# Two-layer graph attention network with gated and routed expert layers

A Trainium2 kernel in raw Bass, and a series of changes to it. Each change is traced through the code, then its result is given.

The kernel processes 2048 nodes in four chunks of 512: layer 0 is four-head attention followed by eight gated experts, and layer 1 is attention with one value block followed by routed hidden layers. The sync and gpsimd queues load weights and adjacency rows. The tensor engine transposes, projects and attends into eight PSUM banks, and the scalar engine copies each bank out. The vector engine normalises, gates and merges, while gpsimd splits values for heads 1 to 3 and adds outputs into `x`. Everything is ordered by hand: the tensor engine raises `full[b]` when bank b is filled, the scalar engine raises an `ev` semaphore when it has emptied the bank, and `Count` tallies both so that `use` waits for the value that frees the bank.

## The inputs

The reference program's inputs, by name, type and shape:

~~~text
x: float32 [2048, 128]
adj: int32 [2048, 2048]
L0_gnn_W: float32 [128, 128]
L0_gnn_b: float32 [128]
L0_gnn_a: float32 [4, 64]
L0_ffn_Wg: float32 [8, 128]
L0_ffn_bg: float32 [8]
L0_ffn_W1: float32 [8, 512, 128]
L0_ffn_b1: float32 [8, 512]
L0_ffn_W2: float32 [8, 128, 512]
L0_ffn_b2: float32 [8, 128]
L1_gnn_W: float32 [128, 128]
L1_gnn_a: float32 [64, 1]
L1_ffn_route_id: int32 [64]
L1_ffn_Wi: float32 [256, 128]
L1_ffn_bi: float32 [256]
L1_ffn_Wr: float32 [2, 16, 256, 256]
L1_ffn_br: float32 [2, 16, 256]
L1_ffn_Ws: float32 [2, 1, 256, 256]
L1_ffn_bs: float32 [2, 1, 256]
L1_ffn_Wo: float32 [128, 256]
L1_ffn_bo: float32 [128]
~~~

## The kernel

This version passes the check below. Parts that the changes do not touch are left out, as marked.

~~~python
from contextlib import ExitStack
import numpy as np
import concourse.bass as bass
from concourse import mybir
ALU = mybir.AluOpType
ACT = mybir.ActivationFunctionType
F32 = mybir.dt.float32
BF16 = mybir.dt.bfloat16
I32 = mybir.dt.int32
AX_X = mybir.AxisListType.X
RMAX = bass.bass_isa.ReduceOp.max
P = 128
N = 2048
T = N // P
CT = 4
C = T // CT
CW = CT * P
H = 4
DH = P // H
V1 = DH + 1
PARTS = 3
VW = PARTS * V1
QT = 4
Q = T // QT
E0 = 8
HC = 4
E1 = 16
HID = 256
KC = HID // P
L = 2
GRP = 32
GT = P // GRP
EPS = 1e-5
SLOPE = 0.2
BIG = 2.0 ** 40
SHIFT = 60.0
LIFT = 15.0
NEG = -3.0e38
XC = P + 2 * H
XM = XC + 1
class Count:
    def __init__(self):
        self.n, self.off, self.bank = {}, {}, {}
    def event(self, name, by=1):
        self.n[name] = self.n.get(name, 0) + by
        return self.at(name)
    def at(self, name):
        return self.off.get(name, 0) + self.n.get(name, 0)
    def fill(self, b, name):
        self.event(name)
        self.bank[b] = (name, self.n[name])
    def freed(self, b):
        name, n = self.bank[b]
        return name, self.off.get(name, 0) + n
    def enter(self, i, first, per):
        self.at_entry = dict(self.n), dict(self.off), dict(self.bank)
        for name, by in per.items():
            self.off[name] = (i - first) * by + self.off.get(name, 0)
    def leave(self, turns, per):
        n0, off0, bank0 = self.at_entry
        made = {name: n - n0.get(name, 0) for name, n in self.n.items() if n != n0.get(name, 0)}
        assert made == per, (made, per)
        for b, (name, n) in self.bank.items():
            assert bank0.get(b) in ((name, n), (name, n - per.get(name, 0))), (b, name)
        for name, by in per.items():
            self.off[name] = (turns - 1) * by + off0.get(name, 0)
def gnn_moe_stack(nc, a, out):
    with ExitStack() as ctx:
        def sb(name, shape, dt=F32):
            return ctx.enter_context(nc.sbuf_tensor(name, shape, dt))
        def sem(name):
            return ctx.enter_context(nc.semaphore(name))
        maskT = sb("maskT", [P, T, N], BF16)
        x = sb("x", [P, T, P])
        hT = sb("hT", [P, N])
        hTc = sb("hTc", [P, CW])
        xn = sb("xn", [P, CT, P])
        odiv = sb("odiv", [P, CT, P])
        sbc = sb("sbc", [P, H, CW])
        att = sb("att", [P, CT * 2 * VW])
# ... lines 81 to 86 left out
        uf = maskT[:, :, N - 4 * H * V1:N].bitcast(F32).rearrange("p t (h b v) -> p t h b v", h=H, b=2)
        whx0 = arena[:, 8192:8192 + T * XC].rearrange("p (t k) -> p t k", t=T)
        w1 = arena[:, 8192:10240].rearrange("p (s e f) -> p s e f", s=2, e=2)
        w2 = arena[:, 10240:12288].rearrange("p (s e c d) -> p s e c d", s=2, e=2, c=HC)
# ... lines 91 to 94 left out
        def in_arena(parts, *dims):
            n = int(np.prod(dims))
            at[0] += n
            return arena[0:parts, at[0] - n:at[0]]
# ... lines 99 to 172 left out
        bank = [ctx.enter_context(nc.psum_tensor(f"bank{b}", [P, 512], F32)) for b in range(8)]
# ... lines 174 to 195 left out
        s_split = sem("gpsimd_split_step_done")
        s_u = sem("values_ready")
        s_above = sem("scaled_logits_ready")
        s_g = sem("indicator_above_ready")
# ... lines 200 to 203 left out
        s_gex = sem("gate_exp_ready")
        s_comb = sem("combine_weights_ready")
        s_acc = sem("weighted_output_added")
        s_step = sem("product_step_done")
        s_prob = sem("probability_tile_ready")
        s_prob0 = sem("chunk0_probability_tile_ready")
        s_probf = sem("probability_quad_used")
        s_wc = sem("shared_weights_summed")
        s_ohx = sem("onehot_chunk_ready")
        s_out = sem("output_stored")
        ev = {name: sem(what) for name, what in (
            ("ext", "score_weights_ready"), ("mask", "mask_half_row_ready"), ("hTc", "chunk_transposed"),
            ("proj", "projected_half_chunk_ready"), ("rows", "source_row_ready"), ("att", "attention_sums_ready"),
            ("sc", "gate_scores_ready"), ("combT", "combine_weights_transposed"), ("hid", "hidden_block_ready"),
            ("y", "weighted_output_ready"), ("htt", "hidden_tile_ready"),
            ("bound", "weight_norms_ready"))}
        NW = 4 + 2 * H + 2
        NW2 = 6
        NW1 = 7
        NC = 8
        ROWS = (range(6, 8), range(8, 10), range(10, 13), range(13, T))
        HB = (2, 3, 6, 7)
        BANK3 = 2 * C + C * E0
        BANK5 = C * (E0 // 2 + 1)
        FFN_Y = C * (E0 + 1)
        block = ctx.enter_context(nc.Block())
        def more(ap, n):
            return ap.unsqueeze(len(ap.shape)).to_broadcast([*ap.shape, n])
        def split(engine, h, then):
            f = uf[:, :, h, :, :]
            for b in range(2):
                engine.tensor_tensor(uf[:, :, h, b, 0:DH], whx0[:, :, h * DH:(h + 1) * DH],
                                     more(bd[:, :, h, b], DH), ALU.mult)
            then(engine.tensor_copy(uf[:, :, h, :, DH], bd[:, :, h, :]))
            then(engine.tensor_copy(u6[:, :, h, :, 0, :], f))
            then(engine.tensor_tensor(f, f, u6[:, :, h, :, 0, :], ALU.subtract))
            then(engine.tensor_copy(u6[:, :, h, :, 1, :], f))
            if h:
                engine.wait_ge(s_u, h)
            engine.tensor_tensor(u6[:, :, h, :, 2, :], f, u6[:, :, h, :, 1, :], ALU.subtract).then_inc(s_u, 1)
        @block.sync
        def _(sp):
            xin = a["x"].rearrange("(t p) d -> p t d", p=P)
            for c in range(C):
                sp.dma_start(x[:, c * CT:(c + 1) * CT, :], xin[:, c * CT:(c + 1) * CT, :]).then_inc(s_x[c], 16)
            sp.wait_ge(s_const, NC)
            with nc.allow_non_contiguous_dma(reason="small vectors"):
                for s in range(2):
                    sp.dma_start(wnat[s], a[f"gW{s}"]).then_inc(s_w, 16)
                    sp.dma_start(wxs[s][:, 0:P], a[f"gWT{s}"]).then_inc(s_w, 16)
                for h in range(H):
                    for s in range(2):
                        src = a["ga0"][h:h + 1, :] if s == 0 else a["ga1"]
                        sp.dma_start(asel[s][h * DH:(h + 1) * DH, h:2 * H:H],
                                     src.rearrange("o (k d) -> (o d) k", k=2)).then_inc(s_w, 16)
                sp.dma_start(bcol[:, :], a["gb0"].rearrange("o k -> k o")).then_inc(s_w, 16)
            sp.dma_start(brow, a["gb0"].to_broadcast([P, P])).then_inc(s_w, 16)
            sp.dma_start(wgT[:, :], a["wgT"]).then_inc(s_w2, 16)
            sp.dma_start(bg[:, :], a["bg"]).then_inc(s_w2, 16)
            sp.dma_start(b1[:, :, :], a["b1"]).then_inc(s_w2, 16)
            sp.dma_start(b2[:, :], a["b2"]).then_inc(s_w2, 16)
            sp.dma_start(route[:, :], a["route"]).then_inc(s_w2, 16)
            sp.dma_start(route16[:, :], a["route"].to_broadcast([E1, N // GRP])).then_inc(s_w2, 16)
            sp.wait_ge(s_u, H)
            sp.wait_ge(s_arg, 2)
            def load_pair(c, h, wait):
                if wait:
                    sp.wait_ge(full[5], c * (H + 1) + (h if h >= 2 else h - 1))
                e = slice(2 * h, 2 * h + 2)
                sp.dma_start(w1[:, h % 2, :, :], a["w1T"][:, e, :]).then_inc(s_wp[h % 2], 16)
                sp.dma_start(w2[:, h % 2, :, :, :], a["w2T"][:, e, :, :]).then_inc(s_wp[h % 2], 16)
            for h in range(H):
                load_pair(0, h, h >= 2)
            with sp.Fori(1, C) as c:
                for h in range(H):
                    load_pair(c, h, True)
# ... lines 280 to 287 left out
            def select(pair, wait):
                for r in range(2):
                    for l in range(L):
                        for g in range(GT):
# ... lines 292 to 299 left out
                            sp.dma_start(wsel[:, s, :, :].rearrange("p k n -> p (k n)").unsqueeze(1),
                                         a["wrT"][:, l, bass.ds(e, 1), :]).then_inc(s_sel[s], 16)
            sp.wait_ge(s_u, H + C)
            sp.wait_ge(s_exp, 2 + C)
            select(0, False)
# ... lines 305 to 307 left out
        def _(pool):
            nc.gpsimd.memset(ident[:, :], 0.0).then_inc(s_pool, 1)
            for m in (asel[0], asel[1]):
                nc.gpsimd.memset(m[:, :], 0.0).then_inc(s_const, 1)
            nc.gpsimd.memset(ones[:, :], 1.0).then_inc(s_const, 1)
            for i, v in enumerate((SHIFT, SLOPE * SHIFT, -SHIFT, -SLOPE * SHIFT)):
                last = nc.gpsimd.memset(consts[:, i:i + 1], v)
            last.then_inc(s_const, 1)
            nc.gpsimd.iota(first_i[:, :], pattern=[[-1, E0]], base=E0, channel_multiplier=0).then_inc(s_pool, 1)
            nc.gpsimd.iota(chan_i[:, :], pattern=[[0, 1]], base=0, channel_multiplier=1).then_inc(s_pool, 1)
            pool.wait_ge(s_pool, 3)
            nc.gpsimd.affine_select(out=ident[:, :], in_=ident[:, :], compare_op=ALU.not_equal, fill=1.0,
                                    base=0, pattern=[[-1, P]], channel_multiplier=1).then_inc(s_pool, 1)
            nc.gpsimd.tensor_copy(first_w[:, :], first_i[:, :]).then_inc(s_const, 1)
            nc.gpsimd.tensor_copy(chan[:, :], chan_i[:, :]).then_inc(s_const, 1)
            pool.wait_ge(s_pool, 4)
            nc.gpsimd.tensor_copy(identb[:, :], ident[:, :]).then_inc(s_const, 1)
            nc.gpsimd.memset(pmax[:, :], 0.0).then_inc(s_const, 1)
            def load_rows(r):
                if r >= 4:
                    pool.wait_ge(full[7], r - 3 + (0 if r < 8 else 2 if r < 12 else 3))
                pool.dma_start(adj[:, r % 4, :], a["adj"][r * P:(r + 1) * P, :]).then_inc(s_adj[r % 4], 16)
            for r in range(8):
                load_rows(r)
            pool.wait_ge(s_w, 16 * NW)
            for c in range(C):
                pool.wait_ge(s_xn, c + 1)
                xi = x[:, c * CT:(c + 1) * CT, :]
                nc.gpsimd.tensor_tensor(xi, xi, brow.unsqueeze(1).to_broadcast([P, CT, P]),
                                        ALU.add).then_inc(s_xb, 1)
            pool.wait_ge(s_pm, 1)
            nc.gpsimd.partition_all_reduce(gmax[:, :], pmax[:, :], P, RMAX).then_inc(s_gm, 1)
            pool.wait_ge(s_exp, 1)
            k = Count()
            def then(ins):
                ins.then_inc(s_split, 1)
                pool.wait_ge(s_split, k.event("split"))
            for h in range(1, H):
                split(nc.gpsimd, h, then)
                for r in {1: range(8, 10), 2: range(10, 12), 3: range(12, T)}[h]:
                    load_rows(r)
            for n in range(FFN_Y):
                c, e = divmod(n, E0 + 1)
                pool.wait_ge(ev["y"], n + 1)
                if e:
                    pool.wait_ge(s_acc, n)
                xi = x[:, c * CT:(c + 1) * CT, :]
                nc.gpsimd.tensor_tensor(xi, xi, ysb[:, e % 3, :].rearrange("p (t d) -> p t d", d=P),
                                        ALU.add).then_inc(s_acc, 1)
                if c == C - 1 and e in (2, 3, 5, E0):
                    g = (2, 3, 5, E0).index(e)
                    tiles = slice(g * CT, (g + 1) * CT)
                    pool.wait_ge(s_exp, 3 + g)
                    nc.gpsimd.tensor_tensor(v1[:, tiles, 0:P], whx1[:, tiles, 0:P],
                                            v1[:, tiles, P:P + 1].to_broadcast([P, CT, P]),
                                            ALU.mult).then_inc(s_u, 1)
            pool.wait_ge(s_w2, 16 * NW2)
            nc.gpsimd.tensor_copy(routef[:, :], route16[:, :]).then_inc(s_pool, 1)
            pool.wait_ge(s_pool, 5)
            nc.gpsimd.tensor_scalar(onehot[:, :], routef[:, :], chan[:, 0:1], None,
                                    ALU.is_equal).then_inc(s_pool, 1)
            pool.wait_ge(s_w1, 16 * NW1)
            nc.gpsimd.tensor_tensor(brs, brs, bsr, ALU.add).then_inc(s_wc, 1)
            for l in range(L):
                for kc in range(KC):
                    d = ws[:, l, kc * HID + kc * P:kc * HID + (kc + 1) * P]
                    nc.gpsimd.tensor_tensor(d, d, ident[:, :], ALU.add).then_inc(s_wc, 1)
            pool.wait_ge(s_pool, 6)
            outv = out.rearrange("(t p) d -> p t d", p=P)
            for c in range(C):
                nc.gpsimd.tensor_copy(ohx[:, :].rearrange("e (g i) -> e g i", i=GRP),
                                      more(onehot[:, c * CT * GT:(c + 1) * CT * GT], GRP)).then_inc(s_ohx, 1)
                for i in range(CT):
                    pool.wait_ge(ev["y"], FFN_Y + c * CT + i + 1)
                    xi = x[:, c * CT + i, :]
                    nc.gpsimd.tensor_tensor(xi, xi, ysb[:, 0, i * P:(i + 1) * P], ALU.add).then_inc(s_acc, 1)
                pool.wait_ge(s_acc, FFN_Y + c * CT + CT)
                pool.dma_start(outv[:, c * CT:(c + 1) * CT, :],
                               x[:, c * CT:(c + 1) * CT, :]).then_inc(s_out, 16)
            pool.wait_ge(s_out, 16 * C)
        @block.tensor
        def _(pe):
            k = Count()
            mm = nc.tensor.matmul
            def use(b, event):
                if b in k.bank:
                    name, v = k.freed(b)
                    pe.wait_ge(ev[name], v)
                k.fill(b, event)
            def ln_transpose(b=6, src=xn):
                pe.wait_ge(s_xn, k.event("xn"))
                use(b, "hTc")
                for i in range(CT):
                    last = nc.tensor.transpose(bank[b][:, i * P:(i + 1) * P], src[:, i, :], ident[:, :])
                last.then_inc(full[b], 1)
            def normalised():
                pe.wait_ge(ev["hTc"], k.at("hTc"))
            def mask_rows(r):
                pe.wait_ge(s_adj[r % 4], 16 * (r // 4 + 1))
                for half in range(2):
                    b = 6 + half
                    use(b, "mask")
                    for j in range(T // 2):
                        jt = half * T // 2 + j
                        last = nc.tensor.transpose(bankb[b][:, j * P:(j + 1) * P],
                                                   adj[:, r % 4, jt * P:(jt + 1) * P], identb[:, :])
                    last.then_inc(full[b], 1)
            def project(s, c):
                normalised()
                for i in range(CT):
                    b = 2 + i // 2
                    if i % 2 == 0:
                        use(b, "proj")
                    t = c * CT + i
                    last = mm(bank[b][:, (i % 2) * XM:(i % 2) * XM + XC + s], hT[:, t * P:(t + 1) * P],
                              wxs[s][:, 0:XC + s], start=True, stop=True)
                    if i % 2:
                        last.then_inc(full[b], 1)
            def source_row(h, c):
                b = 6 + h % 2
                use(b, "rows")
                mm(bank[b][:, :], wrep[:, h, :], hT[:, bass.ts(c, CW)], start=True,
                   stop=True).then_inc(full[b], 1)
            def attend(h):
                use(0, "att")
                use(1, "att")
                for q in range(Q):
                    pe.wait_ge(s_ind, k.event("ind"))
                    for j in range(QT):
                        t = q * QT + j
                        for i in range(CT):
                            for b in range(2):
                                o = (i % 2) * 2 * VW + b * VW
                                last = mm(bank[i // 2][:, o:o + VW], ind[:, q, b, j, i * P:(i + 1) * P],
                                          u[:, (t * H + h) * 2 + b, :, :],
                                          start=(t == 0 and i % 2 == 0 and b == 0), stop=(t == T - 1),
                                          skip_group_check=True)
                            if t == T - 1 and i % 2:
                                last.then_inc(full[i // 2], 1)
                    if q < Q - 1:
                        last.then_inc(s_indf, 1)
            def scores():
                ln_transpose()
                normalised()
                use(4, "sc")
                for i in range(CT):
                    o = bank[4][:, i * E0:(i + 1) * E0]
                    mm(o, hTc[:, i * P:(i + 1) * P], wgT[:, :], start=True, stop=False)
                    last = mm(o, ones[0:1, :], bg[:, :], start=False, stop=True)
                last.then_inc(full[4], 1)
            def combine():
                pe.wait_ge(s_comb, k.event("comb"))
                use(6, "combT")
                for i in range(CT):
                    last = nc.tensor.transpose(bank[6][0:E0, i * P:(i + 1) * P], comb[:, i, :], ident[:, :])
                last.then_inc(full[6], 1)
                pe.wait_ge(ev["combT"], k.at("combT"))
                use(5, "y")
                for i in range(CT):
                    last = mm(bank[5][:, i * P:(i + 1) * P], combT[:, i, :], b2[:, :], start=True, stop=True)
                last.then_inc(full[5], 1)
            def first_layer(pair):
                s = pair % 2
                pe.wait_ge(s_wp[s], k.event(f"pair{s}", 32))
                for e in (2 * pair, 2 * pair + 1):
                    for c in range(HC):
                        b = HB[c]
                        use(b, "hid")
                        mm(bank[b][:, :], w1[:, s, e % 2, c * P:(c + 1) * P], hTc[:, :], start=True,
                           stop=True).then_inc(full[b], 1)
            def second_layer(pair):
                s = pair % 2
                for e in (2 * pair, 2 * pair + 1):
                    b = 4 + e % 2
                    use(b, "y")
                    pe.wait_ge(ev["hid"], k.at("hid") - (HC if e % 2 == 0 else 0))
                    for i in range(CT):
                        for c in range(HC):
                            last = mm(bank[b][:, i * P:(i + 1) * P], hid[:, e % 2, c, i * P:(i + 1) * P],
                                      w2[:, s, e % 2, c, :], start=(c == 0), stop=(c == HC - 1))
                    last.then_inc(full[b], 1)
            pe.wait_ge(s_const, NC)
            for r in range(CT):
                mask_rows(r)
            pe.wait_ge(s_w, 16 * NW)
            pe.wait_ge(s_brep, 1)
            use(6, "ext")
            mm(bank[6][:, 0:8], wnat[0], asel[0][:, :], start=True, stop=True)
            mm(bank[6][:, 8:16], wnat[1], asel[1][:, :], start=True, stop=True)
            mm(bank[6][:, 16:24], brep, asel[0][:, :], start=True, stop=True).then_inc(full[6], 1)
            for c in range(C):
                ln_transpose((6, 4)[c % 2], (xn, odiv)[c % 2])
                project(0, c)
            pe.wait_ge(s_rep, H)
            for h in range(H):
                source_row(h, 0)
            pe.wait_ge(s_wsq, 1)
            use(6, "bound")
            mm(bank[6][:, 0:2 * H + 1], ones[:, :], wsq[:, :], start=True, stop=True).then_inc(full[6], 1)
            for r in range(CT, CT + 2):
                mask_rows(r)
            for h in range(H):
                pe.wait_ge(s_u, h + 1)
                attend(h)
                source_row(h, 1)
                for r in ROWS[h]:
                    mask_rows(r)
            def chunk0(next_rows):
                scores()
                first_layer(0)
                for h in range(H):
                    attend(h)
                    source_row(h, next_rows)
                    if h:
                        first_layer(h)
                    second_layer(h)
                    if h == 0:
                        combine()
            pe.wait_ge(s_w2, 16 * NW2)
            chunk0(2)
            per = {"att": 8, "ind": 16, "rows": 4, "xn": 1, "hTc": 1, "sc": 1, "comb": 1, "combT": 1,
                   "hid": 32, "y": 9, "pair0": 64, "pair1": 64}
            with pe.Fori(2, C) as c:
                k.enter(c, 2, per)
                chunk0((c + 1) % C)
                k.leave(C - 2, per)
            def attend1(t, prob=prob, ready=s_prob):
                if t == 0:
                    use(0, "att")
                    use(1, "att")
                pe.wait_ge(ready, k.event("prob0" if ready is s_prob0 else "prob"))
                for i in range(CT):
                    b, o = (0, i * (P + 1)) if i < 3 else (1, 0)
                    last = mm(bank[b][:, o:o + P + 1], prob[:, t % 8, i * P:(i + 1) * P], v1[:, t, :],
                              start=(t == 0 and i in (0, 3)), stop=(t == T - 1), skip_group_check=True)
                    if t == T - 1 and i >= 2:
                        last.then_inc(full[b], 1)
                if t % QT == QT - 1 and t < T - 1:
                    last.then_inc(s_probf, 1)
            def ready(b):
                name, v = k.freed(b)
                pe.wait_ge(ev[name], v)
            def hidden(i):
                b = 2 + i % 2 * 2
                use(b, "htt")
                for m in range(KC):
                    last = mm(bank[b][:, m * P:(m + 1) * P], wiT[:, m * P:(m + 1) * P],
                              hTc[:, i * P:(i + 1) * P], start=True, stop=True)
                last.then_inc(full[b], 1)
            def layer(i, l):
# ... lines 558 to 565 left out
                for g in range(GT):
                    s = (r * L + l) * GT + g
                    pe.wait_ge(s_sel[s], k.event(f"sel{r}{l}{g}", 16))
                    for kc in range(KC):
                        c = kc * P + g * GRP
# ... lines 571 to 574 left out
            def turn(i):
                b = 2 + i % 2 * 2
                ready(b + 1)
                use(b, "htt")
                for kc in range(KC):
                    last = nc.tensor.transpose(bank[b][:, kc * P:(kc + 1) * P],
                                               hn[:, i % 2, kc * P:(kc + 1) * P], ident[:, :])
                last.then_inc(full[b], 1)
            def output(i):
                r, b = i % 2, 3 + i % 2 * 2
                ready(b - 1)
                use(b, "y")
                for kc in range(KC):
                    mm(bank[b][:, 0:P], htt[:, r, L, kc * P:(kc + 1) * P], woT[:, kc, :], start=(kc == 0),
                       stop=False)
                mm(bank[b][:, 0:P], ones[0:1, :], bo[:, :], start=False, stop=True).then_inc(full[b], 1)
            def prepare1(c):
                ln_transpose()
                project(1, c)
                if c == 0:
                    pe.wait_ge(s_rep, 2 * H)
                if c < 2:
                    for h in range(H):
                        source_row(h, c)
            def quad(q):
                pe.wait_ge(s_u, H + 1 + q)
                for t in range(q * QT, (q + 1) * QT):
                    attend1(t, prob0, s_prob0)
# ... lines 603 to 614 left out
            for q in range(1, Q):
                quad(q)
            pe.wait_ge(s_wc, 1 + L * KC)
            def chunk1(next_rows):
                for t in range(QT):
                    attend1(t)
                ln_transpose()
                normalised()
                pe.wait_ge(s_ohx, k.event("ohx"))
                hidden(0)
                for i in range(CT):
# ... lines 626 to 637 left out
            chunk1(2)
            per = {"att": 2, "prob": 16, "rows": 4, "xn": 1, "hTc": 1, "ohx": 1, "htt": 20, "y": 4}
            per.update({f"sel{r}{l}{g}": 32 for r in range(2) for l in range(L) for g in range(GT)})
            with pe.Fori(2, C) as c:
                k.enter(c, 2, per)
                chunk1((c + 1) % C)
                k.leave(C - 2, per)
            ln_transpose()
            normalised()
            pe.wait_ge(s_ohx, k.event("ohx"))
            for i in range(0, CT, 2):
                pair = (i, i + 1)
# ... lines 650 to 659 left out
        def _(act):
            k = Count()
            af = nc.scalar.activation
            def got(b):
                act.wait_ge(full[b], k.event(f"full{b}"))
            def ln_out(c=None, b=6):
                got(b)
                af(hTc[:, :] if c is None else hT[:, c * CW:(c + 1) * CW], bank[b][:, :],
                   ACT.Copy).then_inc(ev["hTc"], 1)
            def mask_rows(r):
                for half in range(2):
                    b = 6 + half
                    got(b)
                    af(maskT[:, half * 8:(half + 1) * 8, r * P:(r + 1) * P],
                       bankb[b].rearrange("p (j i) -> p j i", i=P), ACT.Copy).then_inc(ev["mask"], 1)
            def project(whx, c):
                for half in range(2):
                    b = 2 + half
                    got(b)
                    n = whx.shape[2]
                    af(whx[:, c * CT + 2 * half:c * CT + 2 * half + 2, :],
                       bank[b][:, 0:2 * XM].rearrange("p (t k) -> p t k", t=2)[:, :, 0:n],
                       ACT.Copy).then_inc(ev["proj"], 1)
            def source_row(h):
                got(6 + h % 2)
                af(sbc[:, h, :], bank[6 + h % 2][:, :], ACT.Copy).then_inc(ev["rows"], 1)
            def source_rows1(parity):
                for h in range(H):
                    got(6 + h % 2)
                    af(rows1[:, bass.ds((parity * H + h) * CW, CW)], bank[6 + h % 2][:, :], ACT.Exp,
                       bias=nmx[:, h:h + 1], scale=SLOPE).then_inc(ev["rows"], 1)
            def sums(*widths):
                v = k.event("sums") - 1
                if not (isinstance(v, int) and v <= 0):
                    act.wait_ge(s_attf, v)
                o = 0
                for b, w in enumerate(widths):
                    got(b)
                    af(att[:, o:o + w], bank[b][:, 0:w], ACT.Copy).then_inc(ev["att"], 1)
                    o += w
            def y_slot(slots):
                v = k.event("y") - slots
                if not (isinstance(v, int) and v <= 0):
                    act.wait_ge(s_acc, v)
            def scores():
                ln_out()
                got(4)
                af(sc[:, :, :], bank[4][:, 0:CT * E0].rearrange("p (t e) -> p t e", e=E0),
                   ACT.Copy).then_inc(ev["sc"], 1)
            def gate():
                act.wait_ge(s_gap, k.event("gap"))
                af(gst[:, 3, :], gst[:, 2, :], ACT.Exp).then_inc(s_gex, 1)
            def combine():
                got(6)
                af(combT[:, :, :], bank[6][0:E0, :].rearrange("p (t i) -> p t i", i=P),
                   ACT.Copy).then_inc(ev["combT"], 1)
                y_slot(3)
                got(5)
                af(ysb[:, 2, :], bank[5][:, :], ACT.Copy).then_inc(ev["y"], 1)
            def first_layer(pair):
                for e in (2 * pair, 2 * pair + 1):
                    for c in range(HC):
                        got(HB[c])
                        af(hid[:, e % 2, c, :], bank[HB[c]][:, :], ACT.Relu,
                           bias=b1[:, e, c:c + 1]).then_inc(ev["hid"], 1)
            def second_layer(e):
                if e == 0:
                    act.wait_ge(s_comb, k.event("comb"))
                y_slot(3)
                got(4 + e % 2)
                for i in range(CT):
                    last = af(ysb[:, (e if e < 2 else e + 1) % 3, i * P:(i + 1) * P],
                              bank[4 + e % 2][:, i * P:(i + 1) * P], ACT.Copy, scale=comb[:, i, e:e + 1])
                last.then_inc(ev["y"], 1)
            for r in range(CT):
                mask_rows(r)
            got(6)
            af(wxs[0][:, P:XC], bank[6][:, 0:8], ACT.Copy)
            af(wxs[1][:, P:XC], bank[6][:, 8:16], ACT.Copy)
            af(bac[:, :], bank[6][:, 16:24], ACT.Copy).then_inc(ev["ext"], 1)
            for c in range(C):
                ln_out(c, (6, 4)[c % 2])
                project(whx0, c)
            for h in range(H):
                source_row(h)
            got(6)
            af(wnorm[:, :], bank[6][:, 0:2 * H + 1], ACT.Copy).then_inc(ev["bound"], 1)
            act.wait_ge(s_arg, 1)
            af(bd[:, :, :, 0], dsh[:, :, :], ACT.Exp, bias=consts[:, 0:1])
            af(bd[:, :, :, 1], dsh[:, :, :], ACT.Exp, bias=consts[:, 1:2], scale=SLOPE).then_inc(s_exp, 1)
            act.wait_ge(s_arg, 2)
            af(ab[:, :, :, 0], arg[:, :, :, 0], ACT.Exp, bias=consts[:, 2:3])
            af(ab[:, :, :, 1], arg[:, :, :, 1], ACT.Exp, bias=consts[:, 3:4]).then_inc(s_exp, 1)
            def above(n, h, q):
                if isinstance(n, int) and n == 0:
                    pass
                elif q < Q - 1:
                    act.wait_ge(s_indf, n * (Q - 1) + (q + 1 - (Q - 1)))
                else:
                    act.wait_ge(full[1], n)
                for j in range(QT):
                    last = af(ind[:, q, 1, j, :], sbc[:, h, :], ACT.Relu, bias=nd[:, q * QT + j, h:h + 1],
                              scale=BIG)
                last.then_inc(s_above, 1)
            def head(c, h):
                above(c * H + h + 1, (h + 1) % H, 1)
                sums(4 * VW, 4 * VW)
                source_row(h)
            for q in range(1, Q):
                above(0, 0, q)
                if q < 3:
                    mask_rows(CT + q - 1)
            act.wait_ge(s_xb, C)
            for h in range(H):
                head(0, h)
                if h == 2:
                    act.wait_ge(s_u, H)
                rows = list(ROWS[h])
                for q in (2, 3):
                    for r in rows[q - 2:q - 1]:
                        mask_rows(r)
                    above(h + 1, (h + 1) % H, q)
                for r in rows[2:]:
                    mask_rows(r)
            per = {"sums": 4, "full0": 4, "full1": 4, "full6": 12, "full7": 10, "full4": 5, "gap": 1, "comb": 1,
                   "full5": 5, "y": 9, "full2": 8, "full3": 8}
# ... lines 786 to 804 left out
            def prepare1(c):
                tiles = slice(c * CT, (c + 1) * CT)
                ln_out(c)
                project(whx1, c)
                act.wait_ge(ev["proj"], 2 * C + 2 * (c + 1))
                act.wait_ge(s_nmx, 1)
                for h in range(H):
                    af(nd[:, tiles, h], whx1[:, tiles, P + H + h], ACT.Exp, bias=nmx[:, h:h + 1], scale=-SLOPE)
                af(v1[:, tiles, P], whx1[:, tiles, XC], ACT.Exp, bias=nmx[:, H:H + 1]).then_inc(s_exp, 1)
                if c < 2:
                    source_rows1(c)
# ... lines 816 to 829 left out
            def hidden(i):
                b = 2 + i % 2 * 2
                got(b)
                for m in range(KC):
                    last = af(htt[:, i % 2, 0, m * P:(m + 1) * P], bank[b][:, m * P:(m + 1) * P], ACT.Relu,
                              bias=bi[:, m:m + 1])
                last.then_inc(ev["htt"], 1)
            def layer(i):
                b = 3 + i % 2 * 2
                got(b)
                af(hn[:, i % 2, :], bank[b][:, 0:HID], ACT.Relu).then_inc(ev["htt"], 1)
            def turn(i, l):
                b = 2 + i % 2 * 2
                got(b)
                af(htt[:, i % 2, l + 1, :], bank[b][:, 0:HID], ACT.Copy).then_inc(ev["htt"], 1)
            def output(i):
                b = 3 + i % 2 * 2
                y_slot(CT)
                got(b)
                af(ysb[:, 0, i * P:(i + 1) * P], bank[b][:, 0:P], ACT.Copy).then_inc(ev["y"], 1)
            per = {"sums": 1, "full0": 1, "full1": 1, "full6": 3, "full7": 2, "full2": 6, "full3": 6,
                   "full4": 6, "full5": 6, "y": 4}
            with act.Fori(1, C) as c:
                k.enter(c, 1, per)
                ln_out()
                hidden(0)
                for i in range(CT):
# ... lines 857 to 867 left out
                k.leave(C - 1, per)
            ln_out()
            for i in range(0, CT, 2):
                pair = (i, i + 1)
# ... lines 872 to 881 left out
        def _(dve):
            k = Count()
            v = nc.vector
            def then(ins):
                ins.then_inc(s_dve, 1)
                dve.wait_ge(s_dve, k.event("dve"))
            def statistics(t0, at=0):
                for i in range(CT):
                    last = v.bn_stats(out=halves[:, at + i, :], in_=x[:, t0 + i, :])
                return last
            def moments_of(n):
                mean = [halves[:, 0:n, 1], halves[:, 0:n, 4]]
                v.tensor_tensor(step[:, 0:n], mean[0], mean[1], ALU.subtract)
                v.tensor_tensor(means[:, 0:n], mean[0], mean[1], ALU.add)
                then(v.tensor_tensor(var[:, 0:n], halves[:, 0:n, 2], halves[:, 0:n, 5], ALU.add))
                v.tensor_scalar(means[:, 0:n], means[:, 0:n], 0.5, None, ALU.mult)
                then(v.tensor_tensor(step[:, 0:n], step[:, 0:n], step[:, 0:n], ALU.mult))
                then(v.scalar_tensor_tensor(var[:, 0:n], step[:, 0:n], P / 4.0, var[:, 0:n], ALU.mult, ALU.add))
            def deviations(n):
                moments_of(n)
                then(v.tensor_scalar(var[:, 0:n], var[:, 0:n], 1.0 / P, EPS, ALU.mult, ALU.add))
                inverse_root(n)
            def scale(t0, to=xn, at=0):
                for i in range(CT):
                    last = v.tensor_scalar(to[:, i, :], x[:, t0 + i, :], means[:, at + i:at + i + 1],
                                           rstd[:, at + i:at + i + 1], ALU.subtract, ALU.mult)
                last.then_inc(s_xn, 1)
            def inverse_root(n):
                v.tensor_scalar(nhalf[:, 0:n], var[:, 0:n], -0.5, None, ALU.mult)
                then(v.tensor_scalar(rstd[:, 0:n].bitcast(I32), var[:, 0:n].bitcast(I32), -0.5, 1597463007.0,
                                     ALU.mult, ALU.add))
                for _ in range(3):
                    then(v.tensor_tensor(step[:, 0:n], rstd[:, 0:n], rstd[:, 0:n], ALU.mult))
                    then(v.tensor_tensor(step[:, 0:n], step[:, 0:n], nhalf[:, 0:n], ALU.mult))
                    then(v.scalar_tensor_tensor(rstd[:, 0:n], step[:, 0:n], 1.5, rstd[:, 0:n], ALU.add, ALU.mult))
            def norm(c, unit):
                dve.wait_ge(ev["hTc"], unit)
                if not isinstance(c, int):
                    v.memset(waited[:, :], 0.0)
                then(statistics(c * CT))
                deviations(CT)
                scale(c * CT)
# ... lines 924 to 928 left out
            for c in range(C):
                if c >= 2:
                    dve.wait_ge(ev["hTc"], c - 1)
                scale(c * CT, (xn, odiv)[c % 2], c * CT)
                if c == 0:
                    dve.wait_ge(s_const, NC)
# ... lines 935 to 937 left out
            def replicate(s):
                for h in range(H):
                    v.tensor_scalar(wrep[:, h, :], ones[:, :], wxs[s][:, P + h:P + h + 1], None,
                                    ALU.mult).then_inc(s_rep, 1)
# ... lines 942 to 966 left out
            dve.wait_ge(ev["proj"], 2 * C)
            S0, D0 = whx0[:, :, P:P + H], whx0[:, :, P + H:P + 2 * H]
            then(v.tensor_tensor(nd[:, :, :], D0, bsum[:, :].unsqueeze(1).to_broadcast([P, T, H]), ALU.add))
            then(v.tensor_scalar(thr[:, :, :], nd[:, 0:QT, :], -1.0, None, ALU.mult))
# ... lines 971 to 985 left out
            def merge(c, h):
# ... lines 987 to 998 left out
                then(v.reciprocal(rden[:, :], num[:, :, DH]))
                then(v.tensor_tensor(odiv[:, :, 0:DH], num[:, :, 0:DH], more(rden[:, :], DH), ALU.mult))
                xo = x[:, bass.ts(c, CT), h * DH:(h + 1) * DH]
                then(v.tensor_tensor(xo, xo, odiv[:, :, 0:DH], ALU.add))
            def best(c, unit):
                dve.wait_ge(ev["sc"], unit - C + 1)
# ... lines 1005 to 1017 left out
            def gate(c, unit):
                dve.wait_ge(s_gex, unit - C + 1)
                then(v.tensor_scalar(gst[:, 5, :], gst[:, 3, :], 1.0, None, ALU.add))
                then(v.reciprocal(gst[:, 6, :], gst[:, 5, :]))
                then(v.tensor_tensor(gst[:, 7, :], gst[:, 3, :], gst[:, 6, :], ALU.mult))
                v.tensor_tensor(key[:, :, :], oh[:, 1, :, :], more(gst[:, 7, :], E0), ALU.mult)
                then(v.tensor_tensor(sc2[:, :, :], oh[:, 0, :, :], more(gst[:, 6, :], E0), ALU.mult))
                v.tensor_tensor(comb[:, :, :], key[:, :, :], sc2[:, :, :], ALU.add).then_inc(s_comb, 1)
# ... lines 1026 to 1057 left out
            def norm1(c):
                dve.wait_ge(s_acc, (c + 1) * (E0 + 1))
                dve.wait_ge(ev["hTc"], 2 * C + c)
                then(statistics(c * CT))
                deviations(CT)
                scale(c * CT)
# ... lines 1064 to 1085 left out
            def merge1(c):
                dve.wait_ge(ev["att"], c * 2 + (2 * C * H + 2))
                a3 = att[:, 0:CT * (P + 1)].rearrange("p (t v) -> p t v", v=P + 1)
                then(v.reciprocal(rden[:, :], a3[:, :, P]))
                for i in range(CT):
                    xo = x[:, c * CT + i, :]
                    last = v.scalar_tensor_tensor(xo, a3[:, i, 0:P], rden[:, i:i + 1], xo, ALU.mult, ALU.add)
                last.then_inc(s_attf, 1)
                dve.wait_ge(s_attf, c + (C * H + 1))
# ... lines 1095 to 1107 left out
            def rest(c):
                merge1(c - 1)
                norm(c - 1, c - 1 + 3 * C)
                probabilities(c, False, range(1, Q))
# ... lines 1112 to 1120 left out
def kernel(**inputs):
# ... lines 1122 to 1142 left out
    for name, v in lay.items():
        v = np.ascontiguousarray(v)
        arrays[f"in_{name}"] = v
        args[name] = nc.dram_tensor(f"in_{name}", v.shape, mybir.dt.from_np(v.dtype), kind="ExternalInput").ap()
    out = nc.dram_tensor("out_x", (N, P), F32, kind="ExternalOutput").ap()
# ... lines 1148 to 1151 left out
~~~

## The check

Each version is built for the chip and then run in the instruction-level simulator with its race detector on. The run must end, and the outputs must be finite and agree with the reference within bounds. A version can fail by a data race (a PSUM bank conflict among them), a semaphore race, a deadlock, NaN or inf, wrong values, a read of memory that it has not written, or a refusal by the build. The simulator fills memory that was never written with NaN and refuses most reads of bytes that still belong to an earlier tile.

## Change 1, to the kernel above

~~~diff
--- before.py
+++ after.py
@@ -413,7 +413,7 @@
                                                    adj[:, r % 4, jt * P:(jt + 1) * P], identb[:, :])
                     last.then_inc(full[b], 1)
             def project(s, c):
-                normalised()
+                pe.wait_ge(ev["hTc"], s * 2 * C + c + 1)
                 for i in range(CT):
                     b = 2 + i // 2
                     if i % 2 == 0:
@@ -495,9 +495,11 @@
             mm(bank[6][:, 0:8], wnat[0], asel[0][:, :], start=True, stop=True)
             mm(bank[6][:, 8:16], wnat[1], asel[1][:, :], start=True, stop=True)
             mm(bank[6][:, 16:24], brep, asel[0][:, :], start=True, stop=True).then_inc(full[6], 1)
-            for c in range(C):
-                ln_transpose((6, 4)[c % 2], (xn, odiv)[c % 2])
-                project(0, c)
+            for c in range(C + 1):
+                if c < C:
+                    ln_transpose((6, 4)[c % 2], (xn, odiv)[c % 2])
+                if c:
+                    project(0, c - 1)
             pe.wait_ge(s_rep, H)
             for h in range(H):
                 source_row(h, 0)
@@ -737,9 +739,11 @@
             af(wxs[0][:, P:XC], bank[6][:, 0:8], ACT.Copy)
             af(wxs[1][:, P:XC], bank[6][:, 8:16], ACT.Copy)
             af(bac[:, :], bank[6][:, 16:24], ACT.Copy).then_inc(ev["ext"], 1)
-            for c in range(C):
-                ln_out(c, (6, 4)[c % 2])
-                project(whx0, c)
+            for c in range(C + 1):
+                if c < C:
+                    ln_out(c, (6, 4)[c % 2])
+                if c:
+                    project(whx0, c - 1)
             for h in range(H):
                 source_row(h)
             got(6)
~~~

The change makes `project` wait on `ev["hTc"]` for `s * 2 * C + c + 1` and, on both the tensor and scalar engines, runs chunk c's transpose step before chunk c - 1's projection. Two things are to be checked: whether that count is reached only after `hT` holds chunk c in both layers, and whether both engines' waits on banks 2, 3, 4 and 6 can always be met.

Each `ln_out(c, ...)` writes `hT[:, c * CW:(c + 1) * CW]` and raises `ev["hTc"]`. The Trainium skill's PSUM page says that the scalar engine's queue is strict FIFO and that an engine's increment fires on completion, so in layer 0 counts 1 to 4 mean chunks 0 to 3, which is c + 1. In layer 1 `norm1` waits for `2 * C + c` before it rewrites `xn` for chunk c, so that chunk's transpose is event 8 + c + 1, the value that the formula gives for s = 1. The count holds in both layers.

Both engines now go through transposes and projections as T0, T1, P0, T2, P1, T3, P2, P3. On `full[6]` four mask rows and "ext" come first, then chunks 0 and 2 as 6 and 7 on both sides; bank 4 has chunks 1 and 3 as 1 and 2. T0 waits for `ev["ext"]` at 1, T2 for `hTc` at 1, T3 for `hTc` at 2. P1 to P3 wait for `ev["proj"]` at 2c - 1 and 2c, raised when the scalar engine drains projection c - 1. Each increment belongs to a step that stands earlier in the common order, so every wait is met.

Verdict: it passes the check.

Result: the version passed the check.

## Change 2, to the kernel above

~~~diff
--- before.py
+++ after.py
@@ -343,9 +343,11 @@
                 ins.then_inc(s_split, 1)
                 pool.wait_ge(s_split, k.event("split"))
             for h in range(1, H):
+                if h > 1:
+                    pool.wait_ge(s_u, h)
                 split(nc.gpsimd, h, then)
-                for r in {1: range(8, 10), 2: range(10, 12), 3: range(12, T)}[h]:
-                    load_rows(r)
+            for r in range(12, T):
+                load_rows(r)
             for n in range(FFN_Y):
                 c, e = divmod(n, E0 + 1)
                 pool.wait_ge(ev["y"], n + 1)
@@ -498,6 +500,7 @@
             for c in range(C):
                 ln_transpose((6, 4)[c % 2], (xn, odiv)[c % 2])
                 project(0, c)
+                mask_rows(CT + c)
             pe.wait_ge(s_rep, H)
             for h in range(H):
                 source_row(h, 0)
~~~

The change adds a wait on `s_u` before `split` for h > 1, replaces the row loads between splits with a loop over `range(12, T)` after them, and adds `mask_rows(CT + c)` to the tensor engine's projection loop. Two things are to be checked: whether every row is loaded into `adj` before its transposes, and whether fills of banks 6 and 7 match the scalar engine's drains in order and number.

The first loop loads rows 0 to 7, and the new loop loads 12 to 15. `ROWS` still names 8 to 11, which no line loads now. That is a fault, but `mask_rows(8)` comes after the projection loop, and the late loads stand behind `pool.wait_ge(s_exp, 1)`, first raised after the scalar engine's projection loop. The rows that the projection loop asks for first, 4 and 5, are loaded.

On the tensor engine `mask_rows(4)` follows `project(0, 0)`. It makes the seventh fill of bank 6 and books it as mask event 9. `mask_rows(5)`, after `project(0, 1)`, then meets `use(6, "mask")`, which waits for `ev["mask"]` at 9. The scalar engine has raised that semaphore eight times, for rows 0 to 3, and its next `mask_rows` stands after its whole projection loop.

In that loop `ln_out(2, 6)` asks for `full[6]` at 7 and takes row 4's mask for chunk 2. `project(whx0, 2)` then asks for `full[2]` at 3. Only two projections have filled bank 2; the third stands behind `mask_rows(5)`. The tensor engine needs mask event 9, the scalar engine needs that projection, and neither moves.

Verdict: it deadlocks.

Result: the version deadlocked.

~~~text
DeadlockException: Deadlock detected!
simulate(): machine quiescent with 68 timeline(s) still parked — deadlock:
  core 0 I-1078: parked on DeviceAcquire { device: Engine { engine: PE, component: WAIT_STAGE }, role: OTHER, parts: DeviceParts { mask: 65535, mode: 0 } }
  core 0 I-1078: parked on SemWait { wait: SyncWait { sync_type: semaphore, id: 169, ant_name: Some("mask_half_row_ready"), wait_mode: sem_ge_imm, wait_value: Some(9), wait_reg: None }, receive_overhead_ns: 29 }
  core 0 I-1079: parked on DeviceAcquire { device: Engine { engine: PE, component: WAIT_STAGE }, role: OTHER, parts: DeviceParts { mask: 65535, mode: 0 } }
  core 0 I-1080: parked on DeviceAcquire { device: Engine { engine: PE, component: WAIT_STAGE }, role: OTHER, parts: DeviceParts { mask: 65535, mode: 0 } }
[cut]
~~~

## Change 3, to the kernel above

~~~diff
--- before.py
+++ after.py
@@ -238,8 +238,6 @@
             then(engine.tensor_copy(u6[:, :, h, :, 0, :], f))
             then(engine.tensor_tensor(f, f, u6[:, :, h, :, 0, :], ALU.subtract))
             then(engine.tensor_copy(u6[:, :, h, :, 1, :], f))
-            if h:
-                engine.wait_ge(s_u, h)
             engine.tensor_tensor(u6[:, :, h, :, 2, :], f, u6[:, :, h, :, 1, :], ALU.subtract).then_inc(s_u, 1)
         @block.sync
         def _(sp):
@@ -343,6 +341,8 @@
                 ins.then_inc(s_split, 1)
                 pool.wait_ge(s_split, k.event("split"))
             for h in range(1, H):
+                if h > 1:
+                    pool.wait_ge(s_u, h)
                 split(nc.gpsimd, h, then)
                 for r in {1: range(8, 10), 2: range(10, 12), 3: range(12, T)}[h]:
                     load_rows(r)
~~~

The change removes the wait on `s_u` before the last instruction of `split` and has gpsimd wait for `s_u` at h before `split` for h > 1. Two things are to be checked: whether `s_u` at h + 1 still means that heads 0 to h of `u6` are written, and whether `s_u` at H still means that `whx0` is no longer read when `load_pair` writes `w1`.

`sp.wait_ge(s_u, H)` needs four increments of `s_u`, and gpsimd's loop `for h in range(1, H)` gives three. Head 0's split therefore runs on another engine, with its own increment. Gpsimd enters its loop after `pool.wait_ge(s_exp, 1)`, which concerns `bd` and not head 0's split. For h = 1 the new `if h > 1:` adds no wait, and inside `split` only `s_split` is waited for, which counts gpsimd's own steps. Nothing puts head 1's increment after head 0's.

The tensor engine's `pe.wait_ge(s_u, h + 1)` at h = 0 asks for 1. Either increment meets it, so the wait may pass with head 1 written and head 0 still being written. From the value 2 on the counts are sound: 2 can only be heads 0 and 1 together, and 3 adds head 2.

`whx0` begins at column 8192 of the arena, as does `w1`. `s_u` at 4 needs all four increments, each on the last instruction of a split whose reads of `whx0` come first, so `load_pair` stays safe. The value 1 no longer names one head: that wait races with gpsimd's first increment, on a chip as well.

Verdict: it fails with a semaphore race.

Result: the version failed with a semaphore race.

~~~text
SemaphoreRace: Pool (I-747) increments semaphore 151:values_ready from 1 to 2 and is not ordered after PE (I-1139)'s wait for it >= 1, which can be met by DVE (I-6294) (incremented it to 1) and also by this update: on hardware the wait may pass after either.
~~~

## Change 4, to the kernel above

~~~diff
--- before.py
+++ after.py
@@ -504,8 +504,6 @@
             pe.wait_ge(s_wsq, 1)
             use(6, "bound")
             mm(bank[6][:, 0:2 * H + 1], ones[:, :], wsq[:, :], start=True, stop=True).then_inc(full[6], 1)
-            for r in range(CT, CT + 2):
-                mask_rows(r)
             for h in range(H):
                 pe.wait_ge(s_u, h + 1)
                 attend(h)
@@ -740,6 +738,7 @@
             for c in range(C):
                 ln_out(c, (6, 4)[c % 2])
                 project(whx0, c)
+                mask_rows(CT + c)
             for h in range(H):
                 source_row(h)
             got(6)
~~~

The change removes the tensor engine's loop of `mask_rows` over `range(CT, CT + 2)` and adds `mask_rows(CT + c)` to the scalar engine's projection loop. Two things are to be checked: whether the scalar engine's drains of banks 6 and 7 match the tensor engine's fills in order and number, and whether the `full[7]` counts in `load_rows` are reached only after the `adj` slot's last read.

The scalar engine's loop begins `ln_out(0, 6)`, `project(whx0, 0)`, `mask_rows(4)`, then `ln_out(1, 4)`. `got(6)` asks for the next count of `full[6]`: 1 to 4 were mask rows 0 to 3, 5 was "ext" and 6 was chunk 0, so `mask_rows(4)` asks for 7. The tensor engine, after chunk 0, transposes chunk 1 into bank 4, and in `project(0, 1)` its `normalised()` waits for `ev["hTc"]` at 2.

That second increment comes from `ln_out(1, 4)`, which stands behind `mask_rows(4)`. The seventh fill of bank 6 is chunk 2's transpose, which stands behind `project(0, 1)`. The circle is closed. The numbers differ too: the tensor engine now fills for 14 rows and the scalar engine drains for 4 + 4 + 2 + 10 = 20, but the circle stops both queues before those totals matter.

`load_rows` for rows 4 to 7 waits for `full[7]` at 1 to 4, the second halves of rows 0 to 3, which are the last reads of those rows in slots 0 to 3. Those hold, and later loads stand behind `pool.wait_ge(s_exp, 1)`, raised after the blocked loop. The tensor and scalar engines wait on each other for good.

Verdict: it deadlocks.

Result: the version deadlocked.

~~~text
DeadlockException: Deadlock detected!
simulate(): machine quiescent with 41 timeline(s) still parked — deadlock:
  core 0 I-1057: parked on SemWait { wait: SyncWait { sync_type: semaphore, id: 170, ant_name: Some("chunk_transposed"), wait_mode: sem_ge_imm, wait_value: Some(2), wait_reg: None }, receive_overhead_ns: 12 }
  core 0 I-4942: parked on SemWait { wait: SyncWait { sync_type: semaphore, id: 106, ant_name: Some("bank6_full"), wait_mode: sem_ge_imm, wait_value: Some(7), wait_reg: None }, receive_overhead_ns: 8 }
  core 0 I-4944: parked on DeviceAcquire { device: Engine { engine: Activation, component: WAIT_STAGE }, role: OTHER, parts: DeviceParts { mask: 65535, mode: 0 } }
  core 0 I-4946: parked on DeviceAcquire { device: Engine { engine: Activation, component: WAIT_STAGE }, role: OTHER, parts: DeviceParts { mask: 65535, mode: 0 } }
[cut]
~~~

## Change 5, on top of change 1

~~~diff
--- before.py
+++ after.py
@@ -495,11 +495,9 @@
             mm(bank[6][:, 0:8], wnat[0], asel[0][:, :], start=True, stop=True)
             mm(bank[6][:, 8:16], wnat[1], asel[1][:, :], start=True, stop=True)
             mm(bank[6][:, 16:24], brep, asel[0][:, :], start=True, stop=True).then_inc(full[6], 1)
-            for c in range(C + 1):
-                if c < C:
-                    ln_transpose((6, 4)[c % 2], (xn, odiv)[c % 2])
-                if c:
-                    project(0, c - 1)
+            for c in range(C):
+                ln_transpose((6, 4)[c % 2], (xn, odiv)[c % 2])
+                project(0, c)
             pe.wait_ge(s_rep, H)
             for h in range(H):
                 source_row(h, 0)
~~~

The change returns the tensor engine's loop to a transpose and a projection of the same chunk in each turn, while the scalar engine still runs `ln_out` one chunk ahead of its `project`. Two things are to be checked: whether the differing orders leave every wait on `full` and `ev` able to be met, and whether banks 2 and 3 are refilled only after `project(whx0, c - 1)` has emptied them.

Call the tensor engine's transposes and projections T and P, and the scalar engine's `ln_out` and `project` L and A. The queues are T0 P0 T1 P1 T2 P2 T3 P3 and L0 L1 A0 L2 A1 L3 A2 A3. Through `full`, each L needs its T and each A its P. Through `ev["hTc"]` at c + 1, each P needs its L; T2 and T3 need L0 and L1. Bank 6 serves chunks 0 and 2 and bank 4 chunks 1 and 3 in that order on both sides, so the counts name the same fills. The order T0 L0 P0 T1 L1 A0 P1 T2 L2 A1 P2 T3 L3 A2 P3 A3 keeps both queues and puts every increment before its wait. The vector engine refills `xn` and `odiv` for chunks 2 and 3 after L0 and L1, which fits as well. No circle exists.

P0 is the first use of banks 2 and 3. It books "proj" events 1 and 2, and P1 to P3 book 3 to 8. `use` makes P1 wait for 1 and 2, P2 for 3 and 4, P3 for 5 and 6. A(c - 1) raises exactly those two after reading bank 2 and then bank 3, so a refill follows the emptying.

Verdict: it passes the check.

Result: the version passed the check.

## Change 6, on top of change 5

~~~diff
--- before.py
+++ after.py
@@ -495,9 +495,11 @@
             mm(bank[6][:, 0:8], wnat[0], asel[0][:, :], start=True, stop=True)
             mm(bank[6][:, 8:16], wnat[1], asel[1][:, :], start=True, stop=True)
             mm(bank[6][:, 16:24], brep, asel[0][:, :], start=True, stop=True).then_inc(full[6], 1)
-            for c in range(C):
-                ln_transpose((6, 4)[c % 2], (xn, odiv)[c % 2])
-                project(0, c)
+            for c in range(C + 1):
+                if c < C:
+                    ln_transpose((6, 4)[c % 2], (xn, odiv)[c % 2])
+                if c:
+                    project(0, c - 1)
             pe.wait_ge(s_rep, H)
             for h in range(H):
                 source_row(h, 0)
@@ -737,11 +739,9 @@
             af(wxs[0][:, P:XC], bank[6][:, 0:8], ACT.Copy)
             af(wxs[1][:, P:XC], bank[6][:, 8:16], ACT.Copy)
             af(bac[:, :], bank[6][:, 16:24], ACT.Copy).then_inc(ev["ext"], 1)
-            for c in range(C + 1):
-                if c < C:
-                    ln_out(c, (6, 4)[c % 2])
-                if c:
-                    project(whx0, c - 1)
+            for c in range(C):
+                ln_out(c, (6, 4)[c % 2])
+                project(whx0, c)
             for h in range(H):
                 source_row(h)
             got(6)
~~~

The change puts the tensor engine's transposes one chunk ahead of its projections and returns the scalar engine to `ln_out` and `project` of the same chunk in each turn. Two things are to be checked: whether transposes into banks 6 and 4 wait until `ln_out` has emptied them, and whether the differing orders leave no cycle among the waits on `full`, `ev["hTc"]` and `ev["proj"]`.

Call the tensor engine's transposes and projections T and P, and the scalar engine's `ln_out` and `project` L and A. Bank 6 last held "ext" when T0 comes, and `use` waits for `ev["ext"]` at 1. T1 is the first use of bank 4, with nothing to wait for. T2 goes into bank 6, booked as `hTc` event 1, and waits for 1; T3 goes into bank 4, booked as event 2, and waits for 2. L0 and L1 raise those counts on the very copies that read banks 6 and 4, so neither bank is overwritten early.

The queues are T0 T1 P0 T2 P1 T3 P2 P3 and L0 A0 L1 A1 L2 A2 L3 A3. Each P waits for `ev["hTc"]` at c + 1, so P0 asks for L0 alone although T1 is already sent. P1 to P3 also need A0 to A2 through `ev["proj"]`; each L needs its T and each A its P through `full`. The order T0 T1 L0 P0 A0 T2 L1 P1 A1 T3 L2 P2 A2 L3 P3 A3 keeps both queues and satisfies each of these, so the waits form no cycle.

Verdict: it passes the check.

Result: the version passed the check.

## Change 7, to the kernel above

~~~diff
--- before.py
+++ after.py
@@ -343,6 +343,8 @@
                 ins.then_inc(s_split, 1)
                 pool.wait_ge(s_split, k.event("split"))
             for h in range(1, H):
+                if h > 1:
+                    pool.wait_ge(s_u, h)
                 split(nc.gpsimd, h, then)
                 for r in {1: range(8, 10), 2: range(10, 12), 3: range(12, T)}[h]:
                     load_rows(r)
~~~

The change adds a gpsimd wait for `s_u` to reach h before `split` for h > 1, and keeps the wait inside `split`. Two things are to be checked: whether `s_u` can reach h without any instruction that stands behind the new wait, and whether the `load_rows` calls between the splits still supply `adj` to the `mask_rows` calls that need it without a cycle of waits.

Inside `split(nc.gpsimd, 1, then)` the line `engine.wait_ge(s_u, h)` holds the last instruction until `s_u` is 1, which is head 0's increment from another engine. That instruction raises `s_u` to 2. The new wait at h = 2 asks for 2, so it needs only what `split` for h = 1 already waited for plus that split's own increment, both ahead of it. At h = 3 it asks for 3, which the split of head 2 supplies. Nothing behind a new wait feeds it.

Rows 8 and 9 are loaded after head 1's split and before the wait at 2. They need `full[7]` at 7 and 8: four mask rows, two source rows, then rows 4 and 5, which the tensor engine transposes before its first `pe.wait_ge(s_u, h + 1)`. Rows 10 and 11 need 9 and 10, made by rows 6 and 7 in the turn h = 0, in which `s_u` need only be 1. Rows 12 to 15 are loaded after head 3's split and need 12 to 15, made by rows 8 to 11. The scalar engine's `act.wait_ge(s_u, H)` comes in its turn h = 2, after it has drained rows 6 to 9. No load waits on a later one, so no cycle arises.

Verdict: it passes the check.

Result: the version passed the check.
